# A change to a kernel

A Trainium2 kernel in Tile. Each change is traced through the code before it is run; then its result is given, and at the end why.

## The inputs

From the reference program:

~~~python
kernel_name = 'mk_sandwich_d1_jaxref_r4_adb6c4'
~~~

The reference program's inputs, by name, type and shape:

~~~text
L0_attn_hidden_states: float32 [4, 1024, 256]
L0_attn_attention_mask: float32 [4, 256]
L0_attn_rel_embeddings: float32 [128, 256]
L0_attn_Wq: float32 [256, 256]
L0_attn_bq: float32 [256]
L0_attn_Wk: float32 [256, 256]
L0_attn_bk: float32 [256]
L0_attn_Wv: float32 [256, 256]
L0_attn_bv: float32 [256]
L0_attn_Wo: float32 [256, 256]
L0_attn_bo: float32 [256]
L0_attn_ln_scale: float32 [256]
L0_attn_ln_bias: float32 [256]
L0_ffn_W1: float32 [8, 256, 1024]
L0_ffn_b1: float32 [8, 1024]
L0_ffn_W2: float32 [8, 1024, 256]
L0_ffn_b2: float32 [8, 256]
L0_ffn_Wr: float32 [256, 8]
L0_ffn_br: float32 [8]
~~~

## The kernel

This version passes the check below. Parts that the changes do not touch are left out, as marked.

~~~python
import math
from contextlib import ExitStack
import concourse.bass as bass
import concourse.tile as tile
from concourse import mybir
from concourse._compat import with_exitstack
F32 = mybir.dt.float32
AF = mybir.ActivationFunctionType
ALU = mybir.AluOpType
AX = mybir.AxisListType
PSUM = bass.MemoryType.PSUM
DRAM = bass.MemoryType.DRAM
P = 128
B, S, C = 4, 1024, 256
NH, D = 16, 16
HP = 32
NG = 4
GH = 4
NT = S // P
NTOK = B * S
SPAN = 64
E, FF = 8, 1024
NFC = FF // P
KC = C // P
W = 512
WIN = 3 * P
TW = 255
TC, TP = P, P
HI, LO = 55, 455
QB = 4
NQ = NT // QB
KA, KM = 20, 21
TB = 256
NX = NTOK // TB - 1
SLOTS = E * NTOK + NTOK
I32 = mybir.dt.int32
SCALE = 1.0 / math.sqrt(D * 3)
@with_exitstack
def tile_layer(
    ctx: ExitStack,
    tc: tile.TileContext,
    x_d, rel_d, wq_d, bq_d, wk_d, bk_d, wv_d, bv_d, wo_d, bo_d, lns_d, lnb_d,
# ... lines 43 to 45 left out
):
    nc = tc.nc
    x_t = x_d.rearrange("b (t p) c -> b p t c", p=P)
    out_r = out_d.rearrange("b s c -> (b s) c")
    const = ctx.enter_context(tc.tile_pool(name="const", bufs=1))
    small = ctx.enter_context(tc.tile_pool(name="small", bufs=4))
    rows = ctx.enter_context(tc.tile_pool(name="rows", bufs=2))
    ident = const.tile([P, P], F32, name="ident")
    nc.sync.dma_start(out=ident, in_=ident_d)
    half = const.tile([P, NT], F32, name="half")
    nc.gpsimd.memset(half, -0.5)
    hbm = ctx.enter_context(tc.tile_pool(name="hbm", bufs=1, space=DRAM))
    x1h = hbm.tile([NTOK + P, C], F32, name="x1h")
    lists = hbm.tile([SLOTS, 1], I32, name="lists")
    b1h = hbm.tile([E, P, NFC], F32, name="b1h")
    dh = hbm.tile([E, C], F32, name="dh")
    rt = ctx.enter_context(tc.tile_pool(name="rt", bufs=1))
    def stats(agg, src):
        st = small.tile([P, 6], F32, name="st")
        nc.vector.bn_stats(out=st, in_=src)
        nc.vector.bn_aggr(out=agg, in_=st)
    def rsqrt(agg, n, eps):
        ve = small.tile([P, NT], F32, name="ve")
        rs = small.tile([P, NT], F32, name="rs")
        nc.vector.tensor_scalar(ve[:, :n], agg[:, :n, 1], eps, None, ALU.add)
        nc.gpsimd.tensor_tensor(rs[:, :n], ve[:, :n], half[:, :n], ALU.pow)
        return rs
    def normalize(dst, src, agg, rs, i):
        nc.vector.tensor_scalar(dst, src, agg[:, i, 0:1], rs[:, i : i + 1], ALU.subtract, ALU.mult)
    with ExitStack() as ax:
        wts = ax.enter_context(tc.tile_pool(name="wts", bufs=1))
        wq = wts.tile([P, KC, NG * P], F32, name="wq")
        wk = wts.tile([P, KC, NG * P], F32, name="wk")
        wv = wts.tile([P, KC, C], F32, name="wv")
        wo = wts.tile([P, KC, C], F32, name="wo")
        tab = wts.tile([P, NG, 2, TW + 1], F32, name="tab")
        bias = wts.tile([P, NG, 3], F32, name="bias")
        keep = wts.tile([P, 2], F32, name="keep")
        obb = wts.tile([P, 4, C], F32, name="obb")
        mask = wts.tile([P, 2, P], F32, name="mask")
        m4 = wts.tile([P, QB, P], F32, name="m4")
        for n, d in enumerate((bo_d, lns_d, lnb_d, bv_d)):
            nc.sync.dma_start(out=obb[:, n, :], in_=d.partition_broadcast(P))
        p_u = ax.enter_context(tc.tile_pool(name="p_u", bufs=7, space=PSUM))
        p_v = ax.enter_context(tc.tile_pool(name="p_v", bufs=1, space=PSUM))
        xin = ax.enter_context(tc.tile_pool(name="xin", bufs=3))
        xts = ax.enter_context(tc.tile_pool(name="xts", bufs=1))
        dram = ax.enter_context(tc.tile_pool(name="dram", bufs=1, space=DRAM))
        xrh = dram.tile([NTOK, C], F32, name="xrh")
        shifts = [[dram.tile([P, GH, W], F32, name=f"shift{n}{m}") for m in range(2)] for n in range(3)]
        def unit():
            return p_u.tile([P, 512], F32, name="u")
        xT = {}
        begun = {}
        def prep(b, t):
            xt = xin.tile([P, 2, C], F32, name="xt")
            nc.sync.dma_start(out=xt, in_=x_t[b][:, t : t + 2, :])
            agg = small.tile([P, NT, 2], F32, name="agg")
            for n in range(2):
                stats(agg[:, n, :], xt[:, n, :])
            begun[b, t] = xt, agg, rsqrt(agg, 2, 1e-5)
        def prep2(b, t):
            xt, agg, rs = begun.pop((b, t))
            if t == 0:
                xT[b] = xts.tile([P, KC, S], F32, name="xT")
            pm = unit()
            for n in range(2):
                normalize(xt[:, n, :], xt[:, n, :], agg, rs, n)
                for k in range(KC):
                    at = (k * 2 + n) * P
                    nc.tensor.transpose(pm[:, at : at + P], xt[:, n, k * P : (k + 1) * P], ident)
            nc.scalar.copy(xT[b][:, :, t * P : (t + 2) * P], pm.rearrange("p (k t) -> p k t", k=KC))
            for n in range(2):
                nc.gpsimd.tensor_tensor(xt[:, n, :], xt[:, n, :], obb[:, 0, :], ALU.add)
            r0 = (b * NT + t) * P
            nc.sync.dma_start(out=xrh[r0 : r0 + 2 * P, :].rearrange("(t p) c -> p t c", p=P), in_=xt)
        wr = rt.tile([P, KC, E], F32, name="wr")
        brb = rt.tile([P, E], F32, name="brb")
        iota = rt.tile([P, E], F32, name="iota")
        ebase = rt.tile([P, E], F32, name="ebase")
        ones_m = rt.tile([P, P], F32, name="ones_m")
        before = rt.tile([P, P], F32, name="before")
        ids = rt.tile([P, B * NT], I32, name="ids")
        count = rt.tile([P, E], F32, name="count")
        rb = rt.tile([P, E * NFC], F32, name="rb")
        drow = rt.tile([E, C], F32, name="drow")
        def route_setup(sp):
# ... lines 133 to 149 left out
            pad = sp.tile([P, SLOTS // P], I32, name="pad")
            nc.gpsimd.memset(pad, NTOK)
            nc.sync.dma_start(out=lists.rearrange("(p n) o -> p (n o)", p=P), in_=pad)
            zero = sp.tile([P, GH * W], F32, name="zero")
# ... lines 154 to 158 left out
        def others_setup(sp):
            b1r = sp.tile([E * NFC, P], F32, name="b1r")
            nc.sync.dma_start(out=b1r, in_=b1_d.rearrange("e (f p) -> (e f) p", p=P))
            b2r = sp.tile([E, C], F32, name="b2r")
# ... lines 163 to 165 left out
            b1c = sp.tile([P, E * NFC], F32, name="b1c")
# ... lines 167 to 172 left out
        with tc.tile_pool(name="setup", bufs=1) as sp:
            raw = sp.tile([P, 2, KC, C], F32, name="raw")
# ... lines 175 to 183 left out
            relr = sp.tile([P, C], F32, name="relr")
            nc.sync.dma_start(out=relr, in_=rel_d)
            brow = sp.tile([1, 2, C], F32, name="brow")
            for n, d in enumerate((bq_d, bk_d)):
                nc.sync.dma_start(out=brow[:, n, :], in_=d.rearrange("(o c) -> o c", o=1))
            hot = sp.tile([P, 2, W], F32, name="hot")
            nc.sync.dma_start(out=hot[:, 0, :], in_=hotc_d)
            nc.sync.dma_start(out=hot[:, 1, :], in_=hotp_d)
            gmask = sp.tile([P, NG], F32, name="gmask")
# ... lines 193 to 199 left out
            bpad = sp.tile([1, 2, NH, HP], F32, name="bpad")
# ... lines 201 to 204 left out
            bcol = sp.tile([P, 2, NG], F32, name="bcol")
# ... lines 206 to 213 left out
            row = sp.tile([P, 5], F32, name="row")
# ... lines 215 to 218 left out
            relT = sp.tile([P, KC, P], F32, name="relT")
# ... lines 220 to 223 left out
            posk = sp.tile([P, NG * P], F32, name="posk")
# ... lines 225 to 229 left out
            far = sp.tile([P, 2, NG, 2], F32, name="far")
            mix = sp.tile([P, 2, NG, P], F32, name="mix")
# ... lines 232 to 248 left out
            wT = sp.tile([P, KC, P], F32, name="wT")
            for n, w in enumerate((wq, wk)):
                for g in range(NG):
# ... lines 252 to 254 left out
                    nc.scalar.copy(wT.rearrange("p k c -> p (k c)"), pm[:, :C])
                    pm = unit()
                    for k in range(KC):
                        nc.tensor.matmul(
                            pm[:, k * P : (k + 1) * P], lhsT=wT[:, k, :], rhs=mix[:, n, g, :], start=True, stop=True
                        )
                    at = D + 2 * n
                    nc.vector.tensor_copy(
                        w[:, :, g * P : (g + 1) * P].rearrange("p k (h e) -> p k h e", e=HP)[:, :, :, at : at + 2],
                        pm[:, :C].rearrange("p (k h e) -> p k h e", k=KC, e=HP)[:, :, :, at : at + 2],
                    )
            pm = unit()
            for n in range(2):
                for g in range(NG):
                    nc.tensor.matmul(
                        pm[:, n * NG + g : n * NG + g + 1], lhsT=mix[:, n, g, :], rhs=bcol[:, n, g : g + 1],
                        start=True, stop=True,
                    )
            for g in range(NG):
                nc.vector.tensor_scalar(bias[:, g, 0:1], pm[:, g : g + 1], SCALE, row[:, 2:3], ALU.mult, ALU.add)
                nc.vector.tensor_tensor(bias[:, g, 0:1], bias[:, g, 0:1], row[:, 3:4], ALU.add)
                for j in range(2):
                    nc.vector.tensor_scalar(
                        bias[:, g, 1 + j : 2 + j], pm[:, NG + g : NG + g + 1], keep[:, j : j + 1], row[:, j : j + 1],
                        ALU.mult, ALU.add,
                    )
                    nc.vector.tensor_tensor(bias[:, g, 1 + j : 2 + j], bias[:, g, 1 + j : 2 + j], row[:, 4:5], ALU.add)
            route_setup(sp)
            others_setup(sp)
        ax.enter_context(tc.manual_schedule())
        qkp = ax.enter_context(tc.tile_pool(name="qkp", bufs=2))
        vp = ax.enter_context(tc.tile_pool(name="vp", bufs=NG + 1))
        stg = ax.enter_context(tc.tile_pool(name="stg", bufs=1))
        ring = ax.enter_context(tc.tile_pool(name="ring", bufs=4))
        ptp = ax.enter_context(tc.tile_pool(name="ptp", bufs=2))
        ctp = ax.enter_context(tc.tile_pool(name="ctp", bufs=1))
        two = ax.enter_context(tc.tile_pool(name="two", bufs=3))
        pv = p_v.tile([P, 512], F32, name="pv")
        nc.vector.memset(pv, 0.0)
        proj = {}
        def project(n, what, t):
            b, g = divmod(n, NG)
            gs, ts = slice(g * P, (g + 1) * P), slice(t, t + 512)
            if (n, what) not in proj:
                for m in ("q",) if what == "q" else ("k", "k_hi"):
                    proj[n, m] = qkp.tile([P, S], F32, name=m)
            w = wq if what == "q" else wk
            pm = unit()
            for kc in range(KC):
                nc.tensor.matmul(pm, lhsT=w[:, kc, gs], rhs=xT[b][:, kc, ts], start=(kc == 0), stop=(kc == KC - 1))
            if what == "q":
                nc.scalar.activation(proj[n, "q"][:, ts], pm, AF.Identity, bias=bias[:, g, 0:1], scale=SCALE)
            else:
                nc.scalar.activation(
                    proj[n, "k_hi"][:, ts], pm, AF.Identity, bias=bias[:, g, 1:2], scale=keep[:, 0:1]
                )
                nc.scalar.activation(proj[n, "k"][:, ts], pm, AF.Identity, bias=bias[:, g, 2:3], scale=keep[:, 1:2])
        vals = {}
        def values(b, t):
            if t == 0:
                vals[b] = []
                for g in range(NG):
                    v = vp.tile([P, NT, GH, D + 1], F32, name="v")
                    nc.gpsimd.memset(v[:, :, :, D:], 1.0)
                    vals[b].append(v)
            pm = unit()
            for j in range(2):
                for kc in range(KC):
                    nc.tensor.matmul(
                        pm[:, j * C : (j + 1) * C], lhsT=xT[b][:, kc, (t + j) * P : (t + j + 1) * P],
                        rhs=wv[:, kc, :], start=(kc == 0), stop=(kc == KC - 1),
                    )
            for j in range(2):
                for g in range(NG):
                    nc.vector.tensor_tensor(
                        vals[b][g][:, t + j, :, :D],
                        pm[:, j * C + g * GH * D : j * C + (g + 1) * GH * D].rearrange("p (h e) -> p h e", e=D),
                        obb[:, 3, g * GH * D : (g + 1) * GH * D].rearrange("p (h e) -> p h e", e=D), ALU.add,
                    )
        near, ends = {}, {}
        def tables(u):
            n, i = divmod(u, NT)
            g = n % NG
            ts = slice(i * P, (i + 1) * P)
            us = [unit() for _ in range(GH)]
            for m, src in enumerate(("q", "k")):
                for h in range(GH):
                    r = h * HP
                    nc.tensor.matmul(
                        us[h][:, m * (TW + 1) : (m + 1) * (TW + 1)], lhsT=proj[n, src][r : r + D, ts],
                        rhs=tab[r : r + D, g, m, :], start=True, stop=True,
                    )
            st = stg.tile([P, GH, 2, TW + 1], F32, name="stage")
            for h in range(GH):
                nc.scalar.copy(st[:, h].rearrange("p m w -> p (m w)"), us[h][:, : 2 * (TW + 1)])
            en = small.tile([P, 2, GH], F32, name="ends")
            nc.gpsimd.tensor_copy(en, st[:, :, :, TW].rearrange("p h m -> p m h"))
            ends[u] = en
            both = []
            for m, (c0, what, bufs) in enumerate(((TC, "qpos", 3), (TP, "kpos", 4))):
                dt = shifts[u % 3][m]
                nc.sync.dma_start(out=dt[:, :, c0 : c0 + TW], in_=st[:, :, m, :TW])
                both.append(ring.tile([P, GH, WIN], F32, name=what, bufs=bufs))
            for m in range(2):
                dt = shifts[u % 3][m]
                skew = bass.AP(tensor=dt.tensor, offset=dt.offset + P - 1, ap=[[GH * W - 1, P], [W, GH], [1, WIN]])
                nc.sync.dma_start(out=both[m], in_=skew)
            near[u] = both
        def mend(u):
            i = u % NT
            for m, skip, c0 in ((0, 0, 0), (1, NT - 1, 2 * P)):
                if i != skip:
                    for h in range(GH):
                        w = near[u][m][:, h, c0 : c0 + P]
                        nc.vector.scalar_tensor_tensor(w, mask[:, m, :], ends[u][:, m, h : h + 1], w, ALU.mult, ALU.add)
        kept, most = {}, {}
        def runs(i):
            x0 = max(i - 1, 0)
            z = min(i + 2, NT)
            xs = [(x0, z, False)]
            if x0 + 4 > NT:
                xs.insert(0, (NT - 4, x0, True))
            else:
                xs.insert(0, (z, x0 + 4, False))
            lo, hi = min(x0, NT - 4), x0 + 4
            ys = []
            if lo > 0:
                ys.append((0, lo, True))
            if hi < NT:
                ys.append((hi, NT, False))
            return xs, ys
        def first_x(u):
            n, i = divmod(u, NT)
            a, z = max(i - 1, 0), min(i + 2, NT)
            nw, w0 = (z - a) * P, (a - i + 1) * P
            xs, _ = runs(i)
            us = [unit() for _ in range(GH)]
            for h in range(GH):
                for c in range(a, z):
                    at = (i - c + 1) * P
                    nc.tensor.matmul(
                        us[h][:, (c - a) * P : (c - a + 1) * P], lhsT=near[u - i + c][1][:, h, at : at + P], rhs=ident,
                        start=(c == a), stop=False, is_transpose=True,
                    )
            for c0, c1, small_k in xs:
                for h in range(GH):
                    r = h * HP
                    at = 0 if c0 == a else nw
                    nc.tensor.matmul(
                        us[h][:, at : at + (c1 - c0) * P], lhsT=proj[n, "q"][r : r + KA, i * P : (i + 1) * P],
                        rhs=proj[n, "k_hi" if small_k else "k"][r : r + KA, c0 * P : c1 * P],
                        start=False, stop=(c0 == a),
                    )
            sn = ring.tile([P, GH, WIN], F32, name="kept", bufs=5)
            mx = small.tile([P, GH, 3], F32, name="mx")
            for h in range(GH):
                nc.vector.tensor_tensor_reduce(
                    out=sn[:, h, w0 : w0 + nw], in0=us[h][:, :nw], in1=near[u][0][:, h, w0 : w0 + nw],
                    scale=1.0, scalar=-3.0e38, op0=ALU.add, op1=ALU.max, accum_out=mx[:, h, 0:1],
                )
                nc.vector.tensor_reduce(mx[:, h, 1:2], us[h][:, nw:], AX.X, ALU.max)
            kept[u], most[u] = sn, mx
        def first_y(u):
            n, i = divmod(u, NT)
            a, z = max(i - 1, 0), min(i + 2, NT)
            nw, w0 = (z - a) * P, (a - i + 1) * P
            _, ys = runs(i)
            us = [unit() for _ in range(GH)]
            at = 0
            for c0, c1, small_k in ys:
                for h in range(GH):
                    r = h * HP
                    nc.tensor.matmul(
                        us[h][:, at : at + (c1 - c0) * P], lhsT=proj[n, "q"][r : r + KA, i * P : (i + 1) * P],
                        rhs=proj[n, "k_hi" if small_k else "k"][r : r + KA, c0 * P : c1 * P], start=True, stop=True,
                    )
                at += (c1 - c0) * P
            mx = most.pop(u)
            for h in range(GH):
                nc.vector.tensor_reduce(mx[:, h, 2:3], us[h], AX.X, ALU.max)
            nc.vector.tensor_reduce(m4[:, i % QB, KM - 1 :: HP], mx, AX.X, ALU.max, negate=True)
            for h in range(GH):
                w = kept[u][:, h, w0 : w0 + nw]
                j = h * HP + KM - 1
                nc.gpsimd.tensor_scalar(w, w, m4[:, i % QB, j : j + 1], 1.0, ALU.add, ALU.mult)
        def maxima(blk):
            n, qb = divmod(blk, NQ)
            pm = unit()
            for t in range(QB):
                nc.tensor.transpose(pm[:, t * P : (t + 1) * P], m4[:, t, :], ident)
            w = proj[n, "q"][:, qb * 512 : (qb + 1) * 512]
            nc.vector.tensor_tensor(w, w, pm, ALU.add)
        def second(blk, c):
            n, qb = divmod(blk, NQ)
            t0 = qb * QB
            us = [unit() for _ in range(GH)]
            a, z = max(c - 1, t0), min(c + 2, t0 + QB)
            for h in range(GH):
                for t in range(a, z):
                    at = (c - t + 1) * P
                    nc.tensor.matmul(
                        us[h][:, (t - t0) * P : (t - t0 + 1) * P], lhsT=kept[n * NT + t][:, h, at : at + P], rhs=ident,
                        start=(t == a), stop=False, is_transpose=True,
                    )
            todo = []
            if a >= z:
                todo.append((t0, t0 + QB, t0 > c))
            else:
                if a > t0:
                    todo.append((t0, a, False))
                if z < t0 + QB:
                    todo.append((z, t0 + QB, True))
            for f0, f1, small_k in todo:
                for h in range(GH):
                    r = h * HP
                    nc.tensor.matmul(
                        us[h][:, (f0 - t0) * P : (f1 - t0) * P],
                        lhsT=proj[n, "k_hi" if small_k else "k"][r : r + KM, c * P : (c + 1) * P],
                        rhs=proj[n, "q"][r : r + KM, f0 * P : f1 * P], start=(a >= z), stop=True,
                    )
            pt = ptp.tile([P, GH, 512], F32, name="pt")
            for h in range(GH):
                nc.scalar.activation(pt[:, h, :], us[h], AF.Exp)
            return pt
        ctxs = {}
        def attend(blk, c, pt, first, last):
            n, qb = divmod(blk, NQ)
            b, g = divmod(n, NG)
            for h in range(GH):
                nc.tensor.matmul(
                    pv[h * HP : h * HP + D + 1, :], lhsT=vals[b][g][:, c, h, :], rhs=pt[:, h, :], start=first, stop=last
                )
            if not last:
                return
            sv = two.tile([P, 512], F32, name="sv")
            nc.scalar.copy(sv, pv)
            tails.append((blk, sv))
        tails = []
        def divide(blk, sv):
            n, qb = divmod(blk, NQ)
            b, g = divmod(n, NG)
            if b not in ctxs:
                ctxs[b] = ctp.tile([P, NT, C], F32, name="ctx")
            pm = unit()
            for t in range(QB):
                nc.tensor.transpose(pm[:, t * P : (t + 1) * P], sv[:, t * P : (t + 1) * P], ident)
            pw = pm.rearrange("p (t h e) -> p t h e", t=QB, e=HP)
            rc = small.tile([P, QB, GH], F32, name="rc")
            nc.vector.reciprocal(rc, pw[:, :, :, D])
            for t in range(QB):
                nc.vector.tensor_tensor(
                    ctxs[b][:, qb * QB + t, g * GH * D : (g + 1) * GH * D].rearrange("p (h e) -> p h e", e=D),
                    pw[:, t, :, :D], rc[:, t, :].unsqueeze(2).to_broadcast([P, GH, D]), ALU.mult,
                )
            if g == NG - 1 and qb == NQ - 1:
                finish(b)
        def others(e):
            w2 = ctp.tile([P, NFC, C], F32, name="w2", tag="o")
            nc.sync.dma_start(out=w2, in_=w2_d[e].rearrange("(f p) c -> p f c", p=P))
            lift = rows.tile([P, NFC, E], F32, name="lift")
            nc.vector.tensor_copy(lift, rb[:, e * NFC : (e + 1) * NFC].unsqueeze(2).to_broadcast([P, NFC, E]))
            nc.vector.memset(lift[:, :, e : e + 1], 0.0)
            begun[e] = w2, lift
        def others2(e):
            w2, lift = begun.pop(e)
            pm = unit()
            for f in range(NFC):
                nc.tensor.matmul(pm[:E, :C], lhsT=lift[:, f, :], rhs=w2[:, f, :], start=(f == 0), stop=(f == NFC - 1))
            nc.vector.tensor_tensor(drow, drow, pm[:E, :C], ALU.add)
            if e == E - 1:
                nc.sync.dma_start(out=dh, in_=drow)
        queue = []
        def finish(b):
            ctx_, o = ctxs[b], ctp.tile([P, NT, C], F32, name="o")
            agg = [small.tile([P, NT, 2], F32, name="agg") for _ in range(3)]
            rs, keep_ = {}, {}
            def turn(t):
                pm = unit()
                for n in range(2):
                    for k in range(KC):
                        at = (n * KC + k) * P
                        nc.tensor.transpose(pm[:, at : at + P], ctx_[:, t + n, k * P : (k + 1) * P], ident)
                cT = two.tile([P, 512], F32, name="cT", tag="sv")
                nc.scalar.copy(cT, pm)
                xr = xin.tile([P, 2, C], F32, name="xr", tag="xt")
                r0 = (b * NT + t) * P
                nc.sync.dma_start(out=xr, in_=xrh[r0 : r0 + 2 * P, :].rearrange("(t p) c -> p t c", p=P))
                keep_[t] = cT, xr
            def out_proj(t):
                cT, xr = keep_.pop(t)
                pm = unit()
                for n in range(2):
                    for k in range(KC):
# ... lines 548 to 554 left out
                if t == NT - 2:
                    rs[0] = rsqrt(agg[0], NT, 1e-7)
            def scale(t):
                for n in range(2):
                    normalize(o[:, t + n, :], o[:, t + n, :], agg[0], rs[0], t + n)
                for n, op in ((1, ALU.mult), (2, ALU.add)):
                    for j in range(2):
                        nc.gpsimd.tensor_tensor(o[:, t + j, :], o[:, t + j, :], obb[:, n, :], op)
            def scaled(t):
                for n in range(2):
                    stats(agg[1][:, t + n, :], o[:, t + n, :])
                if t == NT - 2:
                    rs[1] = rsqrt(agg[1], NT, 1e-5)
                xt = xin.tile([P, 2, C], F32, name="xt")
                nc.sync.dma_start(out=xt, in_=x_t[b][:, t : t + 2, :])
                keep_[t] = xt
            def residual(t):
                xt = keep_.pop(t)
                for n in range(2):
                    normalize(o[:, t + n, :], o[:, t + n, :], agg[1], rs[1], t + n)
                nc.gpsimd.tensor_tensor(o[:, t : t + 2, :], o[:, t : t + 2, :], xt, ALU.add)
                r0 = (b * NT + t) * P
                nc.sync.dma_start(out=x1h[r0 : r0 + 2 * P, :].rearrange("(t p) c -> p t c", p=P), in_=o[:, t : t + 2, :])
            def again(t):
                for n in range(2):
                    stats(agg[2][:, t + n, :], o[:, t + n, :])
                if t == NT - 2:
                    rs[2] = rsqrt(agg[2], NT, 1e-5)
            lg = small.tile([P, NT, E], F32, name="lg", bufs=2)
            def logits(t):
                xn = two.tile([P, 2, C], F32, name="xn", tag="sv")
                pm = unit()
                for n in range(2):
                    normalize(xn[:, n, :], o[:, t + n, :], agg[2], rs[2], t + n)
                    for k in range(KC):
                        at = (n * KC + k) * P
                        nc.tensor.transpose(pm[:, at : at + P], xn[:, n, k * P : (k + 1) * P], ident)
                x2 = two.tile([P, 512], F32, name="x2", tag="sv")
                nc.scalar.copy(x2, pm)
                keep_[t] = x2
# ... lines 595 to 608 left out
            acc = small.tile([P, NT, E], F32, name="acc", bufs=2)
            def choose():
                mx = small.tile([P, NT], F32, name="big")
                nc.vector.tensor_reduce(mx, lg, AX.X, ALU.max)
                io = iota.unsqueeze(1).to_broadcast([P, NT, E])
                nc.vector.tensor_tensor(lg, lg, mx.unsqueeze(2).to_broadcast([P, NT, E]), ALU.is_equal)
                nc.vector.tensor_tensor(lg, lg, io, ALU.mult)
                ix = small.tile([P, NT], F32, name="ix")
                nc.vector.tensor_reduce(ix, lg, AX.X, ALU.min)
                nc.vector.tensor_tensor(lg, io, ix.unsqueeze(2).to_broadcast([P, NT, E]), ALU.is_equal)
                for t in range(NT):
                    nc.vector.tensor_copy(acc[:, t, :], count)
                    nc.vector.tensor_tensor(count, count, lg[:, t, :], ALU.add)
            def place():
                pm = unit()
                pk = pm[:, : NT * E]
                nc.tensor.matmul(pk, lhsT=before, rhs=lg.rearrange("p n e -> p (n e)"), start=True, stop=False)
                nc.tensor.matmul(pk, lhsT=ones_m, rhs=acc.rearrange("p n e -> p (n e)"), start=False, stop=True)
                nc.vector.tensor_tensor(
                    acc, pk.rearrange("p (n e) -> p n e", e=E), ebase.unsqueeze(1).to_broadcast([P, NT, E]), ALU.add
                )
                nc.vector.tensor_tensor(acc, acc, lg, ALU.mult)
                sl = small.tile([P, NT], F32, name="sl")
                nc.vector.tensor_reduce(sl, acc, AX.X, ALU.add)
                si = small.tile([P, NT], I32, name="si")
                nc.vector.tensor_copy(si, sl)
                keep_[NT] = si
            def scatter(t):
                nc.gpsimd.indirect_dma_start(
                    out=lists[:, :], out_offset=bass.IndirectOffsetOnAxis(ap=keep_[NT][:, t : t + 1], axis=0),
                    in_=ids[:, b * NT + t : b * NT + t + 1], in_offset=None,
                )
            pairs = range(0, NT, 2)
            for t in pairs:
                queue.append((turn, t))
                if t:
                    queue.append((out_proj, t - 2))
            queue.append((out_proj, NT - 2))
            for f in (scale, scaled, residual, again):
                for t in pairs:
                    queue.append((f, t))
            for t in pairs:
                queue.append((logits, t))
                if t:
                    queue.append((logits2, t - 2))
            queue.append((logits2, NT - 2))
            queue.append((choose,))
            queue.append((place,))
            for t in range(NT):
                queue.append((scatter, t))
        NU = B * NG * NT
        ORDER = {0: list(range(NT)), 1: [(3 + c) % NT for c in range(NT)]}
        pend = []
        def keys(blk, m):
            order = ORDER[blk % NQ]
            c = order[m]
            pt = second(blk, c)
            step = (blk, c, pt, m == 0, m == NT - 1)
            return step
        for what in ("q", "k"):
            for t in (0, 512):
                project(0, what, t)
        tables(0)
        tables(1)
        mend(0)
        mend(1)
        def slot():
            if queue:
                f, *args = queue.pop(0)
                f(*args)
        for u in range(NU + QB):
            n, i = divmod(u, NT)
            b, g = divmod(n, NG)
            blk, s = u // QB - 1, u % QB
            if u + 2 < NU:
                tables(u + 2)
            if blk >= 0 and s == 0:
                maxima(blk)
            if u < NU and s == 0:
                first_x(u)
            if blk >= 0:
                pend.append(keys(blk, 2 * s))
            if u < NU and s != 0:
                first_x(u)
            slot()
            if len(pend) > 1:
                attend(*pend.pop(0))
            if u < NU:
                first_y(u)
            if tails:
                divide(*tails.pop(0))
            if blk >= 0:
                pend.append(keys(blk, 2 * s + 1))
            slot()
            if len(pend) > 1:
                attend(*pend.pop(0))
            if u < NU:
                if u % 3 == 1 and u // 3 < E:
                    others(u // 3)
                if u % 3 == 0 and 1 <= u // 3 <= E:
                    others2(u // 3 - 1)
                if g == 0 and i < 4:
                    values(b, 2 * i)
                if n + 1 < NU // NT:
                    if i == 4:
                        project(n + 1, "q", 0)
                        project(n + 1, "k", 0)
                    elif i == 5:
                        project(n + 1, "k", 512)
                    elif i == 6:
                        project(n + 1, "q", 512)
                    if g == NG - 1 and b + 1 < B:
                        if 1 <= i < 5:
                            prep2(b + 1, 2 * i - 2)
                        if i < 4:
                            prep(b + 1, 2 * i)
            if u < NU:
                slot()
            if u + 2 < NU:
                mend(u + 2)
        attend(*pend.pop(0))
        divide(*tails.pop(0))
        while queue:
            slot()
    wpool = ctx.enter_context(tc.tile_pool(name="wpool", bufs=2))
    def load_w1(e):
        w = wpool.tile([P, KC, FF], F32, name="w1")
        nc.sync.dma_start(out=w, in_=w1_d[e].rearrange("o (k p) f -> p (o k) f", p=P))
        return w
    def load_w2(e):
        w = wpool.tile([P, NFC, C], F32, name="w2")
        nc.sync.dma_start(out=w, in_=w2_d[e].rearrange("o (f p) c -> p (o f) c", p=P))
        return w
    p_h = ctx.enter_context(tc.tile_pool(name="p_h", bufs=4, space=PSUM))
    p_y = ctx.enter_context(tc.tile_pool(name="p_y", bufs=2, space=PSUM))
    p_x = ctx.enter_context(tc.tile_pool(name="p_x", bufs=2, space=PSUM))
    xg = ctx.enter_context(tc.tile_pool(name="xg", bufs=4))
    hp = ctx.enter_context(tc.tile_pool(name="hp", bufs=2))
    bp = ctx.enter_context(tc.tile_pool(name="bp", bufs=3))
    plan = ctx.enter_context(tc.tile_pool(name="plan", bufs=1))
    TT = TB // P
    def blocks():
        pm = p_x.tile([P, 512], F32, name="px")
        nc.tensor.matmul(pm[:, :E], lhsT=ones_m, rhs=count, start=True, stop=True)
        num = plan.tile([P, E], F32, name="num")
        nc.vector.tensor_copy(num, pm[:, :E])
        steps = plan.tile([P, NX], F32, name="steps")
        nc.gpsimd.iota(steps, pattern=[[1, NX]], base=0, channel_multiplier=0, allow_small_or_imprecise_dtypes=True)
        scaled = plan.tile([P, NX], F32, name="scaled")
        nc.vector.tensor_scalar(scaled, steps, float(TB), float(TB), ALU.mult, ALU.add)
        over = plan.tile([P, E, NX], F32, name="over")
        nc.vector.tensor_tensor(
            over, num.unsqueeze(2).to_broadcast([P, E, NX]), scaled.unsqueeze(1).to_broadcast([P, E, NX]), ALU.is_gt
        )
        cum = plan.tile([P, E + 1], F32, name="cum")
        nc.vector.memset(cum, 0.0)
        nc.vector.tensor_reduce(cum[:, 1:], over, AX.X, ALU.add)
        for e in range(1, E):
            nc.vector.tensor_tensor(cum[:, e + 1 : e + 2], cum[:, e + 1 : e + 2], cum[:, e : e + 1], ALU.add)
        hot = plan.tile([P, NX, E + 1], F32, name="hot")
        nc.vector.tensor_tensor(
            hot, cum.unsqueeze(1).to_broadcast([P, NX, E + 1]), steps.unsqueeze(2).to_broadcast([P, NX, E + 1]), ALU.is_le
        )
        one = plan.tile([P, NX, E], F32, name="one")
        nc.vector.tensor_tensor(one, hot[:, :, :E], hot[:, :, 1:], ALU.subtract)
        base = plan.tile([P, E], F32, name="base")
        nc.vector.tensor_scalar(base, cum[:, :E], -float(TB), -float(E * NTOK), ALU.mult, ALU.add)
        nc.vector.tensor_tensor(base, base, ebase, ALU.add)
        at = plan.tile([P, NX, E], F32, name="at")
        nc.vector.tensor_tensor(
            at, base.unsqueeze(1).to_broadcast([P, NX, E]), scaled.unsqueeze(2).to_broadcast([P, NX, E]), ALU.add
        )
        nc.vector.tensor_tensor(at, at, one, ALU.mult)
        num_e = plan.tile([P, E], F32, name="num_e")
        nc.vector.tensor_scalar(num_e, iota, float(E), None, ALU.add)
        nc.vector.tensor_tensor(one, one, num_e.unsqueeze(1).to_broadcast([P, NX, E]), ALU.mult)
        both = plan.tile([P, 2, NX], F32, name="both")
        nc.vector.tensor_reduce(both[:, 0, :], at, AX.X, ALU.add)
        nc.vector.tensor_scalar(both[:, 0, :], both[:, 0, :], float(E * NTOK), None, ALU.add)
        nc.vector.tensor_reduce(both[:, 1, :], one, AX.X, ALU.add)
        res = plan.tile([P, 2, NX], I32, name="res")
        nc.vector.tensor_copy(res, both)
        return res
    def fetch(e, slot):
        it = bp.tile([P, TT], I32, name="it", bufs=4)
        nc.sync.dma_start(out=it, in_=lists[slot, :].rearrange("(p n) o -> p (n o)", n=TT))
        b1s = bp.tile([P, NFC], F32, name="b1s")
        nc.sync.dma_start(out=b1s, in_=b1h[e].rearrange("o p f -> (o p) f"))
        ds_ = bp.tile([1, C], F32, name="ds")
        nc.sync.dma_start(out=ds_, in_=dh[e])
        x = xg.tile([P, TT, C], F32, name="x")
# ... lines 800 to 804 left out
        agg = small.tile([P, NT, 2], F32, name="agg")
# ... lines 806 to 808 left out
        x2T = hp.tile([P, KC, TB], F32, name="x2T", bufs=3)
        for n in range(TT):
            xn = rows.tile([P, C], F32, name="xn")
            normalize(xn, x[:, n, :], agg, rs, n)
            pm = p_x.tile([P, 512], F32, name="px")
# ... lines 814 to 817 left out
    def layer1(w1, x2T, b1s):
        h = hp.tile([P, NFC, TB], F32, name="h")
        for f0 in range(0, NFC, 2):
            ph = p_h.tile([P, 2, TB], F32, name="ph")
# ... lines 822 to 835 left out
    def layer2(w2, h, it, x, ds_):
        agg = small.tile([P, NT, 2], F32, name="agg")
        py = p_y.tile([P, TT, C], F32, name="py")
# ... lines 839 to 844 left out
        for n in range(TT):
            y = rows.tile([P, C], F32, name="o", bufs=5)
# ... lines 847 to 853 left out
    NB = E + NX
    which = {}
    def place(i):
        if i < E:
            return slice(i, i + 1), slice(i * NTOK, i * NTOK + TB)
        s = nc.sync.value_load(found[0:1, 0, i - E : i - E + 1], min_val=0, max_val=E * NTOK)
        e = nc.sync.value_load(found[0:1, 1, i - E : i - E + 1], min_val=0, max_val=E - 1)
        return bass.ds(e, 1), bass.ds(s, TB)
    def begin(i):
        e, slot = place(i)
        which[i] = fetch(e, slot), (load_w1(e), load_w2(e))
# ... lines 865 to 870 left out
_INS = [
# ... lines 872 to 875 left out
def _bucket(r):
    a = abs(r)
    if a <= 32:
        return 31 if a < 32 else 32
    n = math.ceil(round(math.log(a / 32) / math.log(127 / 32) * 31, 9)) + 32
    return n if r > 0 else -n
def _constants():
# ... lines 883 to 897 left out
    iota = np.tile(np.arange(E, dtype=np.float32) - E, (P, 1))
    return {"ident": np.eye(P, dtype=np.float32), "hotc": hotc, "hotp": hotp, "gmask": gmask,
            "sel": sel, "esel": esel, "iota": iota}
def kernel(**inputs):
# ... lines 902 to 908 left out
    for name, a in given.items():
        arrays[f"in_{name}_dram"] = a
        args.append(nc.dram_tensor(f"in_{name}_dram", a.shape, mybir.dt.from_np(a.dtype), kind="ExternalInput").ap())
    out = nc.dram_tensor("out_dram", (B, S, C), F32, kind="ExternalOutput").ap()
# ... lines 913 to 917 left out
~~~

## The check

Each version is built for the chip and then run in the instruction-level simulator with its race detector on. The run must end, and the outputs must be finite and agree with the reference within bounds. A version can fail by a data race, a semaphore race, a deadlock, NaN or inf, wrong values, a read of memory that it has not written, or a refusal by the build. The simulator fills memory that was never written with NaN and refuses most reads of bytes that still belong to an earlier tile. Tile gives a tile its slot at its first write; tiles of one tag take their slots in the order in which the code first writes them, while other ready work may be reordered; a deadlock over slots is found when the kernel is built.

## Change 1, to the kernel above

~~~diff
--- before.py
+++ after.py
@@ -383,19 +383,24 @@
             if hi < NT:
                 ys.append((hi, NT, False))
             return xs, ys
+        banks = {}
+        def turn_x(u):
+            n, i = divmod(u, NT)
+            a, z = max(i - 1, 0), min(i + 2, NT)
+            us = banks["x", u] = [unit() for _ in range(GH)]
+            for h in range(GH):
+                for c in range(a, z):
+                    at = (i - c + 1) * P
+                    nc.tensor.matmul(
+                        us[h][:, (c - a) * P : (c - a + 1) * P], lhsT=near[u - i + c][1][:, h, at : at + P], rhs=ident,
+                        start=(c == a), stop=False, is_transpose=True,
+                    )
         def first_x(u):
             n, i = divmod(u, NT)
             a, z = max(i - 1, 0), min(i + 2, NT)
             nw, w0 = (z - a) * P, (a - i + 1) * P
             xs, _ = runs(i)
-            us = [unit() for _ in range(GH)]
-            for h in range(GH):
-                for c in range(a, z):
-                    at = (i - c + 1) * P
-                    nc.tensor.matmul(
-                        us[h][:, (c - a) * P : (c - a + 1) * P], lhsT=near[u - i + c][1][:, h, at : at + P], rhs=ident,
-                        start=(c == a), stop=False, is_transpose=True,
-                    )
+            us = banks.pop(("x", u))
             for c0, c1, small_k in xs:
                 for h in range(GH):
                     r = h * HP
@@ -444,10 +449,10 @@
                 nc.tensor.transpose(pm[:, t * P : (t + 1) * P], m4[:, t, :], ident)
             w = proj[n, "q"][:, qb * 512 : (qb + 1) * 512]
             nc.vector.tensor_tensor(w, w, pm, ALU.add)
-        def second(blk, c):
+        def turn_near(blk, c):
             n, qb = divmod(blk, NQ)
             t0 = qb * QB
-            us = [unit() for _ in range(GH)]
+            us = banks["s", blk, c] = [unit() for _ in range(GH)]
             a, z = max(c - 1, t0), min(c + 2, t0 + QB)
             for h in range(GH):
                 for t in range(a, z):
@@ -456,6 +461,11 @@
                         us[h][:, (t - t0) * P : (t - t0 + 1) * P], lhsT=kept[n * NT + t][:, h, at : at + P], rhs=ident,
                         start=(t == a), stop=False, is_transpose=True,
                     )
+        def second(blk, c):
+            n, qb = divmod(blk, NQ)
+            t0 = qb * QB
+            us = banks.pop(("s", blk, c))
+            a, z = max(c - 1, t0), min(c + 2, t0 + QB)
             todo = []
             if a >= z:
                 todo.append((t0, t0 + QB, t0 > c))
@@ -659,12 +669,38 @@
         NU = B * NG * NT
         ORDER = {0: list(range(NT)), 1: [(3 + c) % NT for c in range(NT)]}
         pend = []
+        def where(blk, m):
+            return blk, ORDER[blk % NQ][m]
         def keys(blk, m):
-            order = ORDER[blk % NQ]
-            c = order[m]
-            pt = second(blk, c)
-            step = (blk, c, pt, m == 0, m == NT - 1)
-            return step
+            c = ORDER[blk % NQ][m]
+            pend.append((blk, c, second(blk, c), m == 0, m == NT - 1))
+        def sums(keep):
+            if len(pend) > keep:
+                attend(*pend.pop(0))
+        def extras(u):
+            n, i = divmod(u, NT)
+            b, g = divmod(n, NG)
+            if u >= NU:
+                return
+            if u % 3 == 1 and u // 3 < E:
+                others(u // 3)
+            if u % 3 == 0 and 1 <= u // 3 <= E:
+                others2(u // 3 - 1)
+            if g == 0 and i < 4:
+                values(b, 2 * i)
+            if n + 1 < NU // NT:
+                if i == 4:
+                    project(n + 1, "q", 0)
+                    project(n + 1, "k", 0)
+                elif i == 5:
+                    project(n + 1, "k", 512)
+                elif i == 6:
+                    project(n + 1, "q", 512)
+                if g == NG - 1 and b + 1 < B:
+                    if 1 <= i < 5:
+                        prep2(b + 1, 2 * i - 2)
+                    if i < 4:
+                        prep(b + 1, 2 * i)
         for what in ("q", "k"):
             for t in (0, 512):
                 project(0, what, t)
@@ -677,56 +713,37 @@
                 f, *args = queue.pop(0)
                 f(*args)
         for u in range(NU + QB):
-            n, i = divmod(u, NT)
-            b, g = divmod(n, NG)
             blk, s = u // QB - 1, u % QB
+            one = u < NU
+            two_ = blk >= 0
+            if two_ and s == 0:
+                maxima(blk)
+            extras(u)
+            if one:
+                turn_x(u)
+                first_x(u)
             if u + 2 < NU:
                 tables(u + 2)
-            if blk >= 0 and s == 0:
-                maxima(blk)
-            if u < NU and s == 0:
-                first_x(u)
-            if blk >= 0:
-                pend.append(keys(blk, 2 * s))
-            if u < NU and s != 0:
-                first_x(u)
+            sums(1)
             slot()
-            if len(pend) > 1:
-                attend(*pend.pop(0))
-            if u < NU:
+            if two_:
+                turn_near(*where(blk, 2 * s))
+                keys(blk, 2 * s)
+            if one:
                 first_y(u)
+            sums(1)
+            slot()
             if tails:
                 divide(*tails.pop(0))
-            if blk >= 0:
-                pend.append(keys(blk, 2 * s + 1))
-            slot()
-            if len(pend) > 1:
-                attend(*pend.pop(0))
-            if u < NU:
-                if u % 3 == 1 and u // 3 < E:
-                    others(u // 3)
-                if u % 3 == 0 and 1 <= u // 3 <= E:
-                    others2(u // 3 - 1)
-                if g == 0 and i < 4:
-                    values(b, 2 * i)
-                if n + 1 < NU // NT:
-                    if i == 4:
-                        project(n + 1, "q", 0)
-                        project(n + 1, "k", 0)
-                    elif i == 5:
-                        project(n + 1, "k", 512)
-                    elif i == 6:
-                        project(n + 1, "q", 512)
-                    if g == NG - 1 and b + 1 < B:
-                        if 1 <= i < 5:
-                            prep2(b + 1, 2 * i - 2)
-                        if i < 4:
-                            prep(b + 1, 2 * i)
-            if u < NU:
+            if two_:
+                turn_near(*where(blk, 2 * s + 1))
+                keys(blk, 2 * s + 1)
+            if one:
                 slot()
             if u + 2 < NU:
                 mend(u + 2)
-        attend(*pend.pop(0))
+        while pend:
+            sums(0)
         divide(*tails.pop(0))
         while queue:
             slot()
~~~

### Trace

1. Hunks in order.
 - Hunk 1 splits the near transposes of `first_x` into `turn_x`. Its four `u` banks pass through `banks["x", u]`.
 - Hunks 2 and 3 split `second` into `turn_near` and `second`, passing four `u` banks through `banks["s", blk, c]`.
 - Hunk 4 makes `keys` append to `pend` itself, and adds `where`, `sums(keep)` and `extras(u)`.
 - Hunk 5 reorders the body: `maxima`, `extras`, `turn_x`/`first_x`, `tables(u + 2)`, `sums`, `slot`, first keys, `first_y`, `sums`, `slot`, `divide`, second keys, `slot`, `mend`. Tags touched by order include `u` (7 banks), `qpos` (3), `kpos` (4), `kept` (5), `pt` (2), `v` (5), `q`/`k`/`k_hi` (2), `xt` (3), `sv` (3).

2. Names. `banks["x", u]` is stored in `turn_x(u)` and popped at once by `first_x(u)`. `where(blk, m)` gives `(blk, ORDER[blk % NQ][m])`, the same c that `keys` computes, so `banks.pop(("s", blk, c))` finds its key. The PE sequence inside each pair is unchanged: transposes open each bank with `start=(c == a)`, then the matmuls follow with `start=False`. Accumulation flags therefore land as before.

3. Do the `near` tiles exist when `turn_x(u)` reads them? It needs near[u-1], near[u] and near[u+1] within the row block. `tables(u + 1)` and `mend(u + 1)` were written in trip u-1, and `tables(0)`, `tables(1)` and their mends precede the loop. Moving `tables(u + 2)` behind `first_x(u)` shortens the life of `qpos` to two tiles and of `kpos` to about three, within 3 and 4.

4. Does `extras` ahead of `first_x` take a slot too soon? `project(n + 1, "q", 0)` at i=4 takes the slot of n-1. The last `second` for n-1 is in block 2n-1, run at i=0..3 of n, so it is already written. `values(b, 0)` takes four of five `v` slots and leaves the preceding batch's g=3 tile alone; g=2 was last attended at about i=4 of g=3. `prep2(b + 1, 0)` at i=1 of g=3 replaces `xT[b]`, whose last reader was `project` in the preceding n. These orders hold.

5. `pend` and `pt`. At u=4, `sums(1)` has nothing to do; the keys raise the length to 1 and then to 2. At u=5, `sums(1)` pops to 1, keys make 2, `sums(1)` pops to 1, keys make 2. At each `second` at most one older `pt` is unattended, so two slots suffice. The tail `while pend: sums(0)` drains both remaining steps, and the last one appends to `tails` before the final `divide`. Nothing is lost there.

6. `maxima(blk)` at s=0 now stands before `first_x(u)`. It reads `m4`, finished by `first_y(4*blk+3)` in the preceding trip, and `first_y(u)` overwrites `m4[:, 0]` later. The query rows are updated before `turn_near`/`second` of the block, so `KM` rows are ready.

7. `xt` has three slots and `scaled` loads four tiles before `residual`. With `divide` now after the second `slot`, `scaled(6)` falls in the third `slot` of a trip and `residual(0)` in the first `slot` of the next. Between them stand `mend`, `first_x`, `tables` and one `attend`. Does any of these wait on a sync DMA queued behind the blocked one? `mend(u + 2)` uses skew loads queued earlier, and the stage copies wait on table stores queued earlier. The path to `residual(0)` stays open.

8. `kept` has five slots: `ring.tile([P, GH, WIN], F32, name="kept", bufs=5)`. Tile u takes the slot of tile u-5, at the first `tensor_tensor_reduce` of `first_x(u)`. Readers of kept tile t are the `turn_near` calls with c in {t-1, t, t+1}. In the old loop `first_x` ran after `keys(blk, 2 * s)` when s != 0; now it always runs before. Does any block need that older order?

9. Block 0 (qb=0, order 0..7), u=4..7. At u=4, slots 0..4 fill. At u=5 tile 5 needs tile 0, read by c=0,1, both written at s=0. At u=6 tile 6 needs tile 1, read by c=0,1,2; c=2 is m=2, written at s=1. At u=7 tile 7 needs tile 2, read by c=1,2,3, done at s=1. At u=8 tile 8 needs tile 3, read by c=2,3,4; c=4 came at s=2. This block closes.

10. Block 1 (qb=1, t0=4), u=8..11, `ORDER[1] = [(3 + c) % NT ...]` = 3,4,5,6,7,0,1,2. Trip u=9, s=1: `first_x(9)` writes tile 9, which needs tile 4. Tile 4 is read by c=3 and c=4 at s=0, and by c=5: `a, z = max(4, 4), min(7, 8)` = 4, 7, so t=4 is included. c=5 is m=2, that is `turn_near(*where(blk, 2 * s))` at s=1, written after `first_x(9)` in this same trip. The old order had that key ahead.

11. Could VectorE just wait while TensorE goes on to `turn_near(1, 5)`? `manual_schedule()` is entered before this loop, so the written order is taken as each engine's order. TensorE first has `tables(11)` with `us = [unit() for _ in range(GH)]`. `turn_x(9)` already holds four of seven `u` banks, and all four are read only by the `tensor_tensor_reduce`/`tensor_reduce` series whose first instruction waits for tile 4's slot. Three banks are left for `tables(11)`; its h=3 matmul needs one of the four. TensorE halts there, ahead of the transposes for c=5.

12. The cycle: tile 9's first write waits for the transpose of c=5 to release tile 4; that transpose sits behind `tables(11)` on TensorE; `tables(11)` waits for a bank that only the stalled VectorE series releases. Tag order for `u` and `kept` follows the written code, so nothing lets c=5's banks be taken first. The Trainium skill, in its SBUF/engine overview, says that engines are tied only by semaphores; here those waits form a ring.

13. Bodies left out (`out_proj`, `logits2`, `_constants` and others) play no part in this ring, and `finish` has not yet been called at u=9.

14. Weighing: names, PSUM groups, `pend`, `v`, `xT`, `xt` and `proj` hold. The `kept` slot at u=9 fails on every run, and before any output is formed. The forecast is a deadlock over slots, to be found at build time.

Verdict before the run: it deadlocks (chance of passing: 4 in 100).

### Result

The version deadlocked.

~~~text
DeadlockException: Deadlock detected!
Tile kept_1737 (needed by I-1739, InstCustomDveAnt from kernel.py::416) is waiting for a slot of tag 'kept' (without tag= or offset=, a tile's tag is its name) of pool 'ring' (bufs=5); all of that tag's slots are held by kept_1057, kept_1196, kept_1344, kept_1463, kept_1583.
Tile u_1750 (needed by I-1754, InstMatmult from kernel.py::343) is waiting for a slot of tag 'u' (without tag= or offset=, a tile's tag is its name) of pool 'p_u' (bufs=7); all of that tag's slots are held by u_1713, u_1714, u_1715, u_1716, u_1747, u_1748, u_1749.
If the tiles on a line above must be live at the same time, raise bufs= for their tag or give some of them another tag.
  line 930, in kernel: with tile.TileContext(nc) as tc:
~~~

## Trying a fix

Steps 10 to 12 found it: kept_1737 is tile 9, whose tag's five holders are tiles 4 to 8; u_1750 is the h=3 bank of `tables(11)`, with u_1713 to u_1716 held by `turn_x(9)`. Only trips with s == 1 need `first_x` behind the first keys.

~~~diff
--- before.py
+++ after.py
@@ -720,5 +720,5 @@
                 maxima(blk)
             extras(u)
-            if one:
+            if one and s != 1:
                 turn_x(u)
                 first_x(u)
@@ -730,4 +730,7 @@
                 turn_near(*where(blk, 2 * s))
                 keys(blk, 2 * s)
+            if one and s == 1:
+                turn_x(u)
+                first_x(u)
             if one:
                 first_y(u)
~~~

At u=9 the transposes for c=5 now precede tile 9. Tiles 10, 11 and 12 replace 5, 6 and 7, whose last readers stand at s=1, s=2 and s=2 of block 1. At s=1 `tables(u + 2)` precedes `first_x(u)`, which needs three `qpos` and four `kpos` tiles, exactly the slots given. No space is added. The remaining risk is `slot` between `attend` and `divide`, with three `sv` slots and bodies left out. Chance of passing: 86 in 100.

The patched version passed the check.

The run confirms that the order closes the deadlock; it was not run on a chip. The patch cures the fault, but also delays `first_x` where no reader requires it: of the trips with s == 1, only those with odd `blk` need that order; at u=5 tile 0's readers are already written. It gives up `first_x` before `tables(u + 2)` in every s == 1 trip below `NU`. The try leaves `sv` with the left-out bodies as a risk.

## Why change 1 failed

The deciding rule is from the check's statement: tiles of one tag take slots in the order in which the code first writes them, so a slot whose last reader is written later needs an engine still free to reach that reader. Before the change, `keys(blk, 2 * s)` stood ahead of `first_x(u)` whenever `s != 0`, and supplied that reader.

On a chip. The build stops while the instructions are being ordered, so no program exists and nothing reaches a chip.

The trace in hindsight. The forecast before the first run was right, and by the real cause. Steps 8 to 12 decided it.

Step 2 is false in one clause: "transposes open each bank". For block 1, c=0, a=4 and z=2, so no transpose runs, and the matmul opens the bank with `start=(a >= z)`. The sequence is still unchanged.

Step 6 says that `maxima(blk)` "now" stands before `first_x(u)`; it did so in the old loop too, and what moved is its place before `tables(u + 2)`. Step 8 leaves out one accessor of a `kept` tile: the in-place `nc.gpsimd.tensor_scalar(w, w, ...)` of `first_y`. For tile 4 it is written at u=4, so the ring stands.

Step 11 took `manual_schedule()` as written order on each engine, which no printed line defines; the message fits that reading. Step 12 names its source wrongly: the Trainium skill says that engines synchronize only through semaphores in its page "Trainium Architecture — The Big Picture". The patched version keeps the change's handling of `pend` and its early `extras`, and it passed, which bears out the trace on `pend`, `v` and `xt` for that order. It also ran with the new `slot` between the last `attend` of a block and `divide`, where `sv` stays live.

To carry over. When a producer is moved ahead of a consumer in a software-pipelined loop, recount for each tag whether the tile whose slot it takes still has a use written later, in every order that the loop runs, and count the slots of other tags held meanwhile.
